# A change to a kernel

A Trainium2 kernel in raw Bass. Each change is traced through the code before it is run; then its result is given, and at the end why.

## The inputs

From the reference program:

~~~python
kernel_name = 'mk_conv_preact_d2_conv_nchw64_8ecc4f'
_drawn_inputs = setup_inputs
def setup_inputs(seed: int = 0):
    np.random.seed(seed)
    _w = jnp.asarray
    def _rec_inputs():
        import jax
        import jax.numpy as jnp
        _gk = jax.random.key(seed)
        x = -0.000125 + 0.9999 * jax.random.normal(jax.random.fold_in(_gk, 1), (8, 64, 256, 256), jnp.float32)
        return x
    x = _rec_inputs()
    def _L0_conv_setup():
        import jax, jax.numpy as jnp
        import numpy as np
        from jax import lax
        KERNEL = 3
        STRIDE = 1
        PADDING = 1
        DILATION = 1
        key = jax.random.key(seed)
        k1, k2, k3, k4, k5 = jax.random.split(key, 5)
        B, C, H, W = (8, 64, 256, 256)
        x = jax.random.normal(k1, (B, C, H, W), dtype=jnp.float32)
        depthwise_weights = jax.random.normal(k2, (C, 1, KERNEL, KERNEL), dtype=jnp.float32)
        pointwise_weights = jax.random.normal(k3, (C, C, 1, 1), dtype=jnp.float32)
        attention_weights = jax.random.normal(k4, (C, C), dtype=jnp.float32)
        global_attention_weight = jax.random.normal(k5, (C, C), dtype=jnp.float32)
        return {'x': x, 'depthwise_weights': depthwise_weights, 'pointwise_weights': pointwise_weights, 'attention_weights': attention_weights, 'global_attention_weight': global_attention_weight}
    _L0_conv_all = _L0_conv_setup()
    _L0_conv_in = {k: v for k, v in _L0_conv_all.items() if k in ('depthwise_weights', 'pointwise_weights', 'attention_weights', 'global_attention_weight', )}
    del _L0_conv_all
    def _L1_conv_setup():
        import jax, jax.numpy as jnp
        import numpy as np
        from jax import lax
        B, CIN, COUT, K, H, W = (32, 64, 64, 3, 160, 160)
        STRIDE, PAD = (1, 1)
        key = jax.random.key(seed)
        kx, kw = jax.random.split(key)
        x = jax.random.normal(kx, (B, CIN, H, W), dtype=jnp.float32)
        fan_in, fan_out = (CIN * K * K, COUT * K * K)
        std = float(np.sqrt(2.0 / (fan_in + fan_out)))
        w = jax.random.normal(kw, (COUT, CIN, K, K), dtype=jnp.float32) * std
        return {'x': x, 'w': w}
    _L1_conv_all = _L1_conv_setup()
    _L1_conv_in = {k: v for k, v in _L1_conv_all.items() if k in ('w', )}
    del _L1_conv_all
    return {
        "x": x,
        "L0_conv_depthwise_weights": _L0_conv_in["depthwise_weights"],
        "L0_conv_pointwise_weights": _L0_conv_in["pointwise_weights"],
        "L0_conv_attention_weights": _L0_conv_in["attention_weights"],
        "L0_conv_global_attention_weight": _L0_conv_in["global_attention_weight"],
        "L1_conv_w": _L1_conv_in["w"],
    }
def setup_inputs(seed=0):
    import zlib
    import numpy as np
    out = dict(_drawn_inputs(seed))
    spreads = {}
    factors = {}
    for name, (base, spread) in spreads.items():
        noise = np.random.default_rng([zlib.crc32(name.encode()), seed]).standard_normal(out[name].shape)
        drawn = base * np.exp(spread * noise) if base else spread * noise
        out[name] = jnp.asarray(drawn.astype(out[name].dtype))
    for name, factor in factors.items():
        out[name] = (out[name] * factor).astype(out[name].dtype)
    return out
~~~

## The kernel

This version passes the check below. Parts that the changes do not touch are left out, as marked.

~~~python
from contextlib import ExitStack
import concourse.bass as bass
import numpy as np
from concourse import mybir
F32 = mybir.dt.float32
F16 = mybir.dt.float16
I16 = mybir.dt.int16
I32 = mybir.dt.int32
ALU = mybir.AluOpType
ACT = mybir.ActivationFunctionType
AX = mybir.AxisListType
RMAX = bass.bass_isa.ReduceOp.max
ds = bass.ds
C = 64
G = 4
HOME = 5
RSTAT = 4
LEAD = 6
SLOTS = 16
PIECES = 16
EPS = 1e-5
PACK = 1536.0
MAGIC = 12582912.0
XSCALE = 64.0
WEXP = 2.0 ** 14
class Chunk:
    def __init__(self, v, off):
        self.i = 4 * v + off
        self.par = off % 2
        self.q = off % 4
        self.half = 2 * v + off // 2
    def at(self, *numbers):
        return isinstance(self.i, int) and self.i in numbers
def conv_preact(nc, x, att, gatt, pwT, dw, w1T, w1n, ident, same_group, members, out):
    NB, _, H, W = x.shape
    NP = H // 2
    NC = NP // G
    NH = NC // 2
    NS = NC - RSTAT
    HW = W // 2
    PW = W + 2
    HPW = HW + 2
    CE = G * W
    NPIECE = NC // PIECES if NC % PIECES == 0 else 1
    NPIECES = NC // NPIECE
# ... lines 46 to 48 left out
    x4 = x.rearrange("b c (q s) w -> b c q (s w)", s=G)
    def place(par, i):
        if isinstance(i, int) and i < HOME:
            return (par * HOME + i) * CE
        return (i + HOME) * CE
    def taken(par, ch):
        at = place(par, ch.i)
        if ch.at(0):
            return [(at, 0, G + 1)]
        if ch.at(HOME - 1):
            return [(at + W, 1, G - 1), (place(par, HOME), G, 1)]
        if ch.at(NC - 1):
            return [(at + W, 1, G - 1)]
        return [(at + W, 1, G)]
    def kept(ch):
        if ch.at(0):
            return [(SLOTS - 1, 0, 1), (0, 1, G)]
        return [(G * ch.q, 1, G - 1 if ch.at(NC - 1) else G)]
    def buf(ch, j):
        return G * ch.par + j
    HEAD = [(0, None), (1, 0), (None, 1), (None, 2), (2, 3), (None, 4), (None, 5), (3, 6), (None, 7), (4, 8),
            (None, 9), (5, 10), (None, 11), (6, 12), (7, 13), (8, 14), (9, 15)]
    LOOP = (4, 7)
    LAST = [(u - LEAD, u) for u in range(4 * LOOP[1], NC)] + [(a, None) for a in range(NC - LEAD, NC)]
    with ExitStack() as ctx:
        def sb(name, shape, dt):
            return ctx.enter_context(nc.sbuf_tensor(name, shape, dt))
        def sem(name):
            return ctx.enter_context(nc.semaphore(name))
        psA = ctx.enter_context(nc.psum_tensor("psA", [128, 2, CE], F32))
        psB = ctx.enter_context(nc.psum_tensor("psB", [128, 2, CE // 2], F32))
        psS = ctx.enter_context(nc.psum_tensor("psS", [128, 512], F32))
        ring = sb("ring", [128, (NC + HOME) * CE], F32)
        stats_x = sb("stats_x", [128, 2, CE], F32)
        xc = sb("xc", [128, 2 * G + 1, W], F32)
        xn = sb("xn", [128, 2 * G + 1, W], F16)
        xh = sb("xh", [128, SLOTS, PW], F16)
        xl = sb("xl", [128, SLOTS, PW], F16)
        sg = sb("sg", [128, 2 * G + 1, PW], F16)
# ... lines 88 to 97 left out
        dwt = sb("dwt", [128, 9], F32)
        xflat = xc[:].rearrange("p a w -> p (a w)")
        W0f = xflat[:, 0:768].rearrange("p (d k m) -> p d k m", d=3, k=4)
        W0t = xflat[:, 768:1536].rearrange("p (d k m) -> p d k m", d=3, k=4)
        rflat = rnd[:].rearrange("p a g w -> p (a g w)")
        w1m = rflat[:, 0:9 * C]
        attx, expd = (rflat[0:C, (9 + 2 * k) * C:(11 + 2 * k) * C].rearrange("p (a c) -> p a c", a=2)
                      for k in range(2))
        nflat = xn[:].rearrange("p a w -> p (a w)").bitcast(F32)
        pwt, idt, GT = (nflat[0:C, k * C:(k + 1) * C] for k in range(3))
        MT = nflat[:, 3 * C:4 * C]
        U2, soft = (nflat[0:C, k * C:(k + 2) * C].rearrange("p (a c) -> p a c", a=2) for k in (4, 6))
        w1t = pk[:].rearrange("p s w -> p (s w)")[:, 0:2 * 9 * C].bitcast(F32).rearrange("p (t c) -> p t c", t=9)
        w1s = suma[:].rearrange("p g w -> p (g w)").bitcast(F16)[:, 0:9 * C].rearrange("p (t c) -> p t c", t=9)
        magic = sb("magic", [128, 1], F32)
        wst = sb("wst", [128, 8], F32)
        aggr = sb("aggr", [128, 2], F32)
        aggr4 = sb("aggr4", [128, 2, 4], F32)
        st4 = sb("st4", [128, 3, 4], F32)
        st = sb("st", [128, 12], F32)
        early = sb("early_sqrt", [C, 1], F32)
        spare = sb("spare", [128, 1], F32)
        mean0 = sb("mean0", [128, 1], F32)
        rstd0 = sb("rstd0", [128, 1], F32)
        mean1 = sb("mean1", [128, 1], F32)
        nmean1 = sb("nmean1", [128, 1], F32)
        osc = sb("osc", [128, 1], F32)
        wmean = sb("wmean", [128, 1], F32)
        w_in = sem("w_in")
        piece_in = [sem(f"piece_in{p}") for p in range(NPIECES)]
        ld = [sem("ring_load_even"), sem("ring_load_odd")]
        lds = [sem("stats_load_even"), sem("stats_load_odd")]
        stored = [sem("store_even"), sem("store_odd")]
        chain = sem("vector_chain")
        stats_chain = sem("stats_chain")
        mean_chain = sem("mean_chain")
        pz = sem("pool_zeroed")
        exps = sem("exps")
        w1sign = sem("w1sign")
        prep_mm = sem("weight_matmuls")
        mt_rdy = sem("mt_ready")
        w0_blocks = sem("w0_blocks")
        abs_rdy = sem("abs_ready")
        amax_rdy = sem("amax_ready")
        scale_rdy = sem("scale_ready")
        w0_rdy = sem("w0_ready")
        amax_all = sem("amax_all")
        w_rdy = sem("weights_ready")
        gt_rdy = sem("gt_ready")
        u_rdy = sem("u_ready")
        bn_done = sem("bn_done")
        bnr_done = sem("bn_of_ring_done")
        xc_rdy = sem("xc_ready")
        xn_rdy = sem("xhigh_plain_ready")
        xh_rdy = sem("xhigh_ready")
        xl_rdy = sem("xlow_ready")
        a_mm = sem("a_products")
        a_post = sem("a_added")
        straight_left = sem("straight_left_bank")
        cross_left = sem("crossing_left_bank")
        sign_left = sem("crossing_left_signs")
        bank_turns = sem("bank_turns")
        sum_rdy = sem("sum_ready")
        avg_rdy = sem("avg_ready")
        mean1_rdy = sem("mean1_ready")
        sg_rdy = sem("signs_ready")
        pk_rdy = sem("packed_ready")
        b_mm = sem("b_products")
        rnd_rdy = sem("rounded_ready")
# ... lines 167 to 172 left out
        LO, HI = (0, C), (C, 128)
        block = ctx.enter_context(nc.Block())
        @block.sync
        def _(sp):
            def load_chunk(img, ch, freed=None):
                n = (img - 1) * NH + ch.half
                if not (isinstance(n, int) and n < 1):
                    sp.wait_ge(ld[ch.par], 32 * n)
                if freed is not None:
                    sp.wait_ge(stored[ch.par], 32 * freed)
                at = place(img % 2, ch.i)
                for r in range(2):
                    sp.dma_start(ring[64 * r:64 * r + 64, ds(at, CE)],
                                 xv[img, r, :, ds(ch.i * G, G), :]).then_inc(ld[ch.par], 16)
            def load_stats(img, ch):
                n = (img - 1) * NS + ch.i - RSTAT
                if not (isinstance(n, int) and n < 2):
                    sp.wait_ge(bn_done, n - 1)
                for r in range(2):
                    sp.dma_start(stats_x[64 * r:64 * r + 64, ch.par, :],
                                 x4[img, :, ds(2 * ch.i + r, 1), :]).then_inc(lds[ch.par], 16)
            def store_chunk(img, ch):
                sp.wait_ge(y_rdy, img * NC + ch.i + 1)
                n = img * NH + ch.half
                if not ch.at(0, 1):
                    sp.wait_ge(stored[ch.par], 32 * n)
                at = place(img % 2, ch.i)
                for r in range(2):
                    sp.dma_start(ov[img, r, :, ds(ch.i * G, G), :],
                                 ring[64 * r:64 * r + 64, ds(at, CE)]).then_inc(stored[ch.par], 16)
            def wait_stored(img, ch):
                sp.wait_ge(stored[ch.par], 32 * (img * NH + ch.half + 1))
            def load_piece(p):
                for r in range(2):
                    lo, hi = p * NPIECE, (p + 1) * NPIECE
                    for a, b in ((lo, min(hi, HOME)), (max(lo, HOME), hi)):
                        if a < b:
                            sp.dma_start(ring[64 * r:64 * r + 64, ds(place(0, a), (b - a) * CE)],
                                         xv[0, r, :, a * G:b * G, :]).then_inc(piece_in[p], 16)
            weights = ((attx[:, 0, :], att), (attx[:, 1, :], gatt), (pwt, pwT), (idt, ident),
                       (grp[:], same_group), (member[:], members), (dwt[0:C], dw), (dwt[C:128], dw),
                       (w1t[0:C], w1T), (w1t[C:128], w1T), (w1m[0:C, :], w1n), (w1m[C:128, :], w1n))
            for k, (dst, src) in enumerate(weights):
                sp.dma_start(dst, src).then_inc(w_in, 16)
                if k % 4 == 3:
                    load_piece(k // 4)
            for p in range(len(weights) // 4, NPIECES):
                load_piece(p)
            for i in range(HOME):
                load_chunk(1, Chunk(0, i))
            for i in range(RSTAT, 2 * RSTAT):
                load_stats(1, Chunk(0, i))
            with sp.Fori(2, NC // 4) as v:
                for q in range(4):
                    load_stats(1, Chunk(v, q))
            def turn(b, u, stats):
                if u.back2 is not None:
                    load_chunk(b + 1, u.back2, b * NH + u.back2.half + 1)
                if stats and u.ahead is not None:
                    load_stats(b + 2, u.ahead)
                if u.back1 is not None:
                    store_chunk(b, u.back1)
            class Around:
                def __init__(self, v, u):
                    static = isinstance(v, int)
                    self.back1 = Chunk(v, u - 1) if not static or u >= 1 else None
                    self.back2 = Chunk(v, u - 2) if not static or u - 2 >= HOME else None
                    self.ahead = Chunk(v, u - 6) if not static or u - 6 >= RSTAT + 2 else None
            def image(b, stats):
                if stats:
                    load_stats(b + 2, Chunk(0, RSTAT))
                    load_stats(b + 2, Chunk(0, RSTAT + 1))
                for u in range(4 * LOOP[0]):
                    turn(b, Around(0, u), stats)
                with sp.Fori(*LOOP) as v:
                    for q in range(4):
                        turn(b, Around(v, q), stats)
                for u in range(4 * LOOP[1], NC + 1):
                    turn(b, Around(0, u), stats)
                if stats:
                    load_stats(b + 2, Chunk(0, 27))
                load_chunk(b + 1, Chunk(0, NC - 1), (b + 1) * NH)
                if stats:
                    load_stats(b + 2, Chunk(0, 28))
                    load_stats(b + 2, Chunk(0, 29))
                    load_chunk(b + 2, Chunk(0, 0))
                    load_chunk(b + 2, Chunk(0, 1))
                    load_stats(b + 2, Chunk(0, 30))
                    load_stats(b + 2, Chunk(0, 31))
                    for i in range(2, HOME):
                        load_chunk(b + 2, Chunk(0, i))
            with sp.Fori(0, NB - 2) as b:
                image(b, True)
            image(NB - 2, False)
            for i in range(8):
                store_chunk(NB - 1, Chunk(0, i))
            with sp.Fori(2, NC // 4) as v:
                for q in range(4):
                    store_chunk(NB - 1, Chunk(v, q))
            wait_stored(NB - 1, Chunk(0, NC - 2))
            wait_stored(NB - 1, Chunk(0, NC - 1))
        @block.gpsimd
        def _(pool):
            for edge in (0, PW - 1):
                nc.gpsimd.memset(xh[:, :, edge:edge + 1], 0.0).then_inc(pz, 1)
                nc.gpsimd.memset(xl[:, :, edge:edge + 1], 0.0).then_inc(pz, 1)
                nc.gpsimd.memset(sg[:, :, edge:edge + 1], 0.0).then_inc(pz, 1)
            nc.gpsimd.memset(magic[:], MAGIC).then_inc(pz, 1)
            pool.wait_ge(amax_rdy, 1)
            nc.gpsimd.partition_all_reduce(wst[:, 1:2], wst[:, 0:1], 128, RMAX).then_inc(amax_all, 1)
            pool.wait_ge(w0_rdy, 2)
            nc.gpsimd.tensor_tensor(W0[:, 1], W0t, W0[:, 0], ALU.subtract).then_inc(w_rdy, 1)
            def low_part(img, ch):
                n = img * NC + ch.i
                pool.wait_ge(xn_rdy, n + 1)
                for slot, j, rows in kept(ch):
                    k = buf(ch, j)
                    ins = nc.gpsimd.tensor_tensor(xl[:, slot:slot + rows, 1:W + 1], xc[:, k:k + rows],
                                                  xn[:, k:k + rows], ALU.subtract)
                ins.then_inc(xl_rdy, 1)
            def image(img):
                for i in range(4):
                    low_part(img, Chunk(0, i))
                with pool.Fori(1, NC // 4 - 1) as v:
                    for q in range(4):
                        low_part(img, Chunk(v, q))
                for i in range(NC - 4, NC):
                    low_part(img, Chunk(0, i))
            image(0)
            with pool.Fori(0, NB - 1) as b:
                image(b + 1)
        @block.scalar
        def _(act):
            for k in range(2):
                act.wait_ge(chain, 4)
                nc.scalar.activation(expd[:, k, :], attx[:, k, :], ACT.Exp, bias=small[:, k, 1:2],
                                     accum_out=small[:, k, 2:3]).then_inc(exps, 1)
            act.wait_ge(w_in, 16 * 12)
            nc.scalar.activation(w1s, w1t, ACT.Sign).then_inc(w1sign, 1)
            act.wait_ge(exps, 2)
            nc.scalar.activation(early[:], small[:, 1, 2:3], ACT.Sqrt)
            act.wait_ge(w1sign, 1)
            for (p0, p1), rows in ((LO, (1, 0, 2)), (HI, (2, 1, 0))):
                for k, dy in enumerate(rows):
                    ins = nc.scalar.activation(W1[p0:p1, :, k, :], w1s[p0:p1, 3 * dy:3 * dy + 3, :], ACT.Copy)
            ins.then_inc(w_rdy, 1)
            act.wait_ge(mt_rdy, 1)
            for (p0, p1), rows in ((LO, (2, 1, 1, 0)), (HI, (1, 0, 2, 1))):
                for k, dy in enumerate(rows):
                    for dx in range(3):
                        ins = nc.scalar.activation(W0f[p0:p1, dx, k, :], MT[p0:p1, :], ACT.Copy,
                                                   scale=dwt[p0:p1, 3 * dy + dx:3 * dy + dx + 1])
            ins.then_inc(w0_blocks, 1)
            act.wait_ge(w0_blocks, 1)
            nc.scalar.activation(W0t, W0f, ACT.Abs).then_inc(abs_rdy, 1)
            act.wait_ge(scale_rdy, 1)
            nc.scalar.activation(W0t, W0f, ACT.Copy, scale=wst[:, 5:6]).then_inc(w0_rdy, 1)
            nc.scalar.activation(W0[:, 0], W0f, ACT.Copy, scale=wst[:, 5:6]).then_inc(w0_rdy, 1)
            act.wait_ge(pz, 7)
            def high_part(img, ch):
                n = img * NC + ch.i
                act.wait_ge(xc_rdy, n + 1)
                if not (isinstance(n, int) and n < 3):
                    act.wait_ge(a_mm, n - 2)
                k0 = buf(ch, 0 if ch.at(0) else 1)
                k1 = buf(ch, G if ch.at(NC - 1) else G + 1)
                nc.scalar.activation(xn[:, k0:k1], xc[:, k0:k1], ACT.Copy).then_inc(xn_rdy, 1)
                for (i0, i1), (o0, o1) in ((LO, HI), (HI, LO)):
                    for slot, j, rows in kept(ch):
                        k = buf(ch, j)
                        ins = nc.scalar.activation(xh[o0:o1, slot:slot + rows, 1:W + 1], xc[i0:i1, k:k + rows],
                                                   ACT.Copy)
                ins.then_inc(xh_rdy, 1)
            def signs(img, ch):
                n = img * NC + ch.i
                if ch.at(0):
                    act.wait_ge(mean1_rdy, img + 1)
                elif not ch.at(1):
                    act.wait_ge(pk_rdy, n - 1)
                for at, j, rows in taken(img % 2, ch):
                    k = buf(ch, j)
                    ins = nc.scalar.activation(sg[:, k:k + rows, 1:W + 1], ring[:, ds(at, rows * W)], ACT.Sign,
                                               bias=nmean1[:, 0:1])
                ins.then_inc(sg_rdy, 1)
            def round_b(img, ch):
                n = img * NC + ch.i
                act.wait_ge(b_mm, n + 1)
                if not ch.at(0, 1):
                    act.wait_ge(y_rdy, n - 1)
                nc.scalar.activation(rnd[:, ch.par], psB[:, ch.par], ACT.Identity, bias=magic[:, 0:1],
                                     scale=1.0 / PACK).then_inc(rnd_rdy, 1)
            def square_root(img):
                act.wait_ge(var_rdy, img + 1)
                nc.scalar.activation(st[:, 6:7], st[:, 5:6], ACT.Sqrt).then_inc(sqrt_rdy, 1)
            square_root(0)
            for i in range(4):
                high_part(0, Chunk(0, i))
            with act.Fori(1, NC // 4 - 1) as v:
                for q in range(4):
                    high_part(0, Chunk(v, q))
            for i in range(NC - 4, NC):
                high_part(0, Chunk(0, i))
            square_root(1)
            high_part(1, Chunk(0, 0))
            def steps(b, order):
                for (a, u), (a1, u1) in zip(order, order[1:]):
                    if u1 is not None and u1 > 0:
                        signs(b, Chunk(0, u1))
                    if a1 is not None and a1 > 1:
                        high_part(b + 1, Chunk(0, a1))
                    if u is not None:
                        round_b(b, Chunk(0, u))
            def image(b, stats):
                high_part(b + 1, Chunk(0, 1))
                signs(b, Chunk(0, 0))
                steps(b, HEAD + [(4 * LOOP[0] - LEAD, 4 * LOOP[0])])
                with act.Fori(*LOOP) as v:
                    for q in range(4):
                        signs(b, Chunk(v, q + 1))
                        high_part(b + 1, Chunk(v, q - LEAD + 1))
                        round_b(b, Chunk(v, q))
                steps(b, LAST)
                if stats:
                    square_root(b + 2)
                    high_part(b + 2, Chunk(0, 0))
            with act.Fori(0, NB - 2) as b:
                image(b, True)
            image(NB - 2, False)
            last = NB - 1
            signs(last, Chunk(0, 0))
            for u in range(4):
                signs(last, Chunk(0, u + 1))
                round_b(last, Chunk(0, u))
            with act.Fori(1, NC // 4 - 1) as v:
                for q in range(4):
                    signs(last, Chunk(v, q + 1))
                    round_b(last, Chunk(v, q))
            for u in range(NC - 4, NC):
                if u < NC - 1:
                    signs(last, Chunk(0, u + 1))
                round_b(last, Chunk(0, u))
        @block.tensor
        def _(pe):
# ... lines 416 to 421 left out
            def mean_average(count):
                pe.wait_ge(sum_rdy, count)
                pe.matmul(psS[:, 0:1], grp[:], st[:, 0:1], start=True, stop=True).then_inc(avg_rdy, 1)
            def gather_stats(img):
                pe.wait_ge(aggr_rdy, img + 1)
                pe.matmul(psS[:, 0:8], grp[:], aggr4[:].rearrange("p a k -> p (a k)"), start=True,
                          stop=True).then_inc(gath_rdy, 1)
            def columns(ch, first, pairs, width):
                slot = (G * ch.q + first - 1) % SLOTS
                cut = min(pairs, SLOTS - slot)
                out = [(slot, cut, 0, cut * width)]
                if cut < pairs:
                    out.append((0, pairs - cut, cut * width, pairs * width))
                return out
            def above_of(ch, g):
                if ch.at(0) and g == 0:
                    return [(SLOTS - 1, 1, W, 2 * W)]
                return columns(ch, 2 * g - 1, 2, W)
            def below_of(ch, g):
                below = columns(ch, 2 * g + 1, 2, W)
                if ch.at(NC - 1) and g == 1:
                    return [(below[0][0], 1, 0, W)]
                return below
            def piece(out0, src0, bank, weights, src, places, width, start, stop):
                for k, (slot, rows, c0, c1) in enumerate(places):
                    mm = pe.matmul(bank[out0:out0 + C, c0:c1], weights[src0:src0 + C, :],
                                   src[src0:src0 + C, slot:slot + rows, width[0]:width[0] + width[1]],
                                   start=start and k == 0, stop=stop and k + 1 == len(places))
                return mm
            def pair(cross, bank, src, dx, width, low, high, start, stop):
                piece(0, C if cross else 0, bank, low[0], src, low[1], (dx, width), start, stop)
                return piece(C, 0 if cross else C, bank, high[0], src, high[1], (dx, width), start, stop)
            def own(ch, g, part, dx, cross, start, stop=False):
                high = part < 2
                src = xh if high else xl
                at = columns(ch, 2 * g, 2, W)
                blk = 0 if high else 2
                wt = W0[:, part % 2, dx]
                return pair(cross, psA[:, ch.par, 2 * W * g:2 * W * g + 2 * W], src, dx, W,
                            (wt[:, blk, :], at), (wt[:, blk + 1, :], at), start, stop)
            def beside(ch, g, part, dx, stop=False):
                bank = psA[:, ch.par, 2 * W * g:2 * W * g + 2 * W]
                wt = W0[:, part % 2, dx]
                if part < 2:
                    return pair(False, bank, xh, dx, W, (wt[:, 3, :], above_of(ch, g)),
                                (wt[:, 2, :], below_of(ch, g)), False, stop)
                return pair(True, bank, xl, dx, W, (wt[:, 1, :], above_of(ch, g)),
                            (wt[:, 0, :], below_of(ch, g)), False, stop)
            def sign_own(ch, dx, cross, start, stop=False):
                at = columns(ch, 0, G, HW)
                return pair(cross, psB[:, ch.par], pk, dx, HW, (W1[:, dx, 0, :], at), (W1[:, dx, 1, :], at),
                            start, stop)
            def sign_beside(ch, dx):
                above = columns(ch, -1, G, HW)
                if ch.at(0):
                    above = [(SLOTS - 1, 1, HW, 2 * HW), (0, 2, 2 * HW, G * HW)]
                below = columns(ch, 1, G, HW)
                if ch.at(NC - 1):
                    below = [(below[0][0], G - 1, 0, (G - 1) * HW)]
                return pair(True, psB[:, ch.par], pk, dx, HW, (W1[:, dx, 2, :], above), (W1[:, dx, 2, :], below),
                            False, False)
            def bank_free(sem, count):
                pe.wait_ge(sem, count)
                pe.sem_inc(bank_turns, 1)
            def straight(img, a, u, k):
                n = None if a is None else img * NC + a.i
                if a is not None and k < 30:
# ... lines 489 to 491 left out
                    if j == 12 and g == 0:
                        pe.wait_ge(xl_rdy, n + 1)
                        pe.sem_inc(bank_turns, 1)
                    if j < 6:
# ... lines 496 to 510 left out
            def crossing(img, a, u, k):
                n = None if a is None else img * NC + a.i
                if a is not None and (k < 12 or 18 <= k < 30):
# ... lines 514 to 516 left out
                    if k == 6:
                        pe.wait_ge(xl_rdy, n + 1)
                        pe.sem_inc(bank_turns, 1)
                    if j < 6:
# ... lines 521 to 534 left out
            def step(img, a, u, between=None):
                if a is not None:
                    n = img * NC + a.i
                    pe.wait_ge(xh_rdy, n + 1)
                    if not (isinstance(n, int) and n < 2):
                        pe.wait_ge(a_post, n - 1)
                    pe.sem_inc(bank_turns, 1)
                for k in range(33):
# ... lines 543 to 550 left out
                    if between is not None and k == 14:
                        between()
            def steps(b, order, stats):
                for a, u in order:
                    between = None
                    if a == 0:
                        between = lambda: mean_average(b + 1)
                    if a == NC - 2 and stats:
                        between = lambda: gather_stats(b + 2)
                    step(b + 1, None if a is None else Chunk(0, a), None if u is None else Chunk(0, u), between)
# ... lines 561 to 567 left out
            for i in range(NC - 4, NC):
                step(0, Chunk(0, i), None, (lambda: gather_stats(1)) if i == NC - 2 else None)
            def image(b, stats):
                steps(b, HEAD, False)
                with pe.Fori(*LOOP) as v:
                    for q in range(4):
                        step(b + 1, Chunk(v, q - LEAD), Chunk(v, q))
                steps(b, LAST, stats)
# ... lines 576 to 587 left out
        def _(dve):
            done = [0]
            def link(ins):
                done[0] += 1
                ins.then_inc(chain, 1)
                dve.wait_ge(chain, done[0])
            def bn_tuples(src, s):
                for g in range(CE // 512):
                    ins = nc.vector.bn_stats(bnt[:, ds(2 * s + g, 1), :].rearrange("p a s -> p (a s)"),
                                             src[:, 512 * g:512 * g + 512])
                return ins
            def stats_piece(p):
                lo, hi = p * NPIECE, (p + 1) * NPIECE
                dve.wait_ge(piece_in[p], 32 * (2 if lo < HOME < hi else 1))
                for i in range(lo, hi):
                    at = place(0, i)
                    ins = bn_tuples(ring[:, at:at + CE], i)
                return ins
# ... lines 606 to 613 left out
            for k in range(2):
                link(nc.vector.reciprocal(small[:, k, 3:4], small[:, k, 2:3]))
                ins = nc.vector.tensor_scalar(soft[:, k, :], expd[:, k, :], small[:, k, 3:4], None, ALU.mult)
            ins.then_inc(gt_rdy, 1)
            stats_piece(3)
            dve.wait_ge(prep_mm, 1)
# ... lines 620 to 634 left out
            dve.wait_ge(amax_all, 1)
            link(nc.vector.tensor_scalar(wst[:, 2:3], wst[:, 1:2], 1e-30, None, ALU.max))
            link(nc.vector.tensor_scalar(wst[:, 3:4].bitcast(I32), wst[:, 2:3].bitcast(I32), 0x7F800000, None,
                                         ALU.bitwise_and))
            link(nc.vector.reciprocal(wst[:, 4:5], wst[:, 3:4]))
            nc.vector.tensor_scalar(wst[:, 5:6], wst[:, 4:5], WEXP, None, ALU.mult).then_inc(scale_rdy, 1)
            nc.vector.tensor_scalar(osc[:], wst[:, 3:4], 1.0 / (WEXP * XSCALE), None, ALU.mult)
            for p in range(8, NPIECES):
                ins = stats_piece(p)
            class Steps:
                def __init__(self, sem, each, img, k=0):
                    self.sem, self.count = sem, img * each + k
                def link(self, ins):
                    self.count = self.count + 1
                    ins.then_inc(self.sem, 1)
                    dve.wait_ge(self.sem, self.count)
            STATS_STEPS = 14
            def landed(img, ch):
                dve.wait_ge(ld[ch.par], 32 * ((img - 1) * NH + ch.half + 1))
            def stats_chunk(img, ch):
                if ch.at(*range(RSTAT)):
                    landed(img, ch)
                    at = place(img % 2, ch.i)
                    bn_tuples(ring[:, ds(at, CE)], ch.i).then_inc(bnr_done, 1)
                    return
                dve.wait_ge(lds[ch.par], 32 * ((img - 1) * (NS // 2) + ch.half - RSTAT // 2 + 1))
                bn_tuples(stats_x[:, ch.par, :], ch.i).then_inc(bn_done, 1)
            def stats_parts(img):
                steps = Steps(stats_chain, STATS_STEPS, img)
                if not (isinstance(img, int) and img == 0):
                    dve.wait_ge(bn_done, img * NS)
                    dve.wait_ge(bnr_done, img * RSTAT)
                nc.vector.memset(spare[:], 0.0)
                steps.link(nc.vector.bn_aggr(aggr[:], bnt[:].rearrange("p n s -> p (n s)")))
                nc.vector.tensor_scalar(aggr4[:, 0, :], member[:], aggr[:, 0:1], None, ALU.mult)
                nc.vector.tensor_scalar(aggr4[:, 1, :], member[:], aggr[:, 1:2], None,
                                        ALU.mult).then_inc(aggr_rdy, 1)
            def stats_of_group(img):
                dve.wait_ge(gath_rdy, img + 1)
                steps = Steps(stats_chain, STATS_STEPS, img, 1)
                steps.link(nc.vector.reduce_sum(st[:, 1:2], psS[:, 0:4], AX.X))
                steps.link(nc.vector.tensor_scalar(st[:, 2:3], st[:, 1:2], 0.25, None, ALU.mult))
                steps.link(nc.vector.tensor_scalar(st4[:, 0, :], psS[:, 0:4], st[:, 2:3], None, ALU.subtract))
                steps.link(nc.vector.tensor_tensor(st4[:, 1, :], st4[:, 0, :], st4[:, 0, :], ALU.mult))
                steps.link(nc.vector.tensor_tensor(st4[:, 2, :], st4[:, 1, :], psS[:, 4:8], ALU.add))
                steps.link(nc.vector.reduce_sum(st[:, 3:4], st4[:, 2, :], AX.X))
                nc.vector.tensor_scalar(st[:, 5:6], st[:, 3:4], 0.25, EPS, ALU.mult, ALU.add).then_inc(var_rdy, 1)
                if not (isinstance(img, int) and img == 0):
                    dve.wait_ge(xc_rdy, img * NC)
                steps.link(nc.vector.tensor_copy(mean0[:], st[:, 2:3]))
                dve.wait_ge(sqrt_rdy, img + 1)
                steps.link(nc.vector.reciprocal(st[:, 7:8], st[:, 6:7]))
                steps.link(nc.vector.tensor_tensor(st[:, 8:9], st[:, 5:6], st[:, 7:8], ALU.mult))
                steps.link(nc.vector.tensor_tensor(st[:, 9:10], st[:, 8:9], st[:, 7:8], ALU.mult))
                steps.link(nc.vector.tensor_scalar(st[:, 10:11], st[:, 9:10], -0.5, 1.5, ALU.mult, ALU.add))
                steps.link(nc.vector.tensor_tensor(st[:, 11:12], st[:, 10:11], st[:, 7:8], ALU.mult))
                steps.link(nc.vector.tensor_scalar(rstd0[:], st[:, 11:12], XSCALE, None, ALU.mult))
            def sum_of_x1(img):
                dve.wait_ge(a_post, (img + 1) * NC)
                nc.vector.reduce_sum(st[:, 0:1], acc[:], AX.X).then_inc(sum_rdy, 1)
            def mean_of_x1(img):
                dve.wait_ge(avg_rdy, img + 1)
                steps = Steps(mean_chain, 1, img)
                steps.link(nc.vector.tensor_scalar(mean1[:], psS[:, 0:1], 1.0 / (4 * NP * W), None, ALU.mult))
                nc.vector.tensor_scalar(nmean1[:], mean1[:], -1.0, None, ALU.mult).then_inc(mean1_rdy, 1)
            def normalise(img, ch):
                n = img * NC + ch.i
                if not (isinstance(img, int) and img == 0):
                    landed(img, ch)
                    if not ch.at(NC - 1):
                        landed(img, ch.next)
                if not (isinstance(n, int) and n < 2):
                    dve.wait_ge(xh_rdy, n - 1)
                    dve.wait_ge(xl_rdy, n - 1)
                for at, j, rows in taken(img % 2, ch):
                    k = buf(ch, j)
                    ins = nc.vector.tensor_scalar(xc[:, k:k + rows], ring[:, ds(at, rows * W)], mean0[:, 0:1],
                                                  rstd0[:, 0:1], ALU.subtract, ALU.mult)
                ins.then_inc(xc_rdy, 1)
            def add_layer0(img, ch):
                dve.wait_ge(a_mm, img * NC + ch.i + 1)
                here = ring[:, ds(place(img % 2, ch.i), CE)]
                nc.vector.scalar_tensor_tensor(out=here, in0=psA[:, ch.par, :], scalar=osc[:, 0:1], in1=here,
                                               op0=ALU.mult, op1=ALU.add,
                                               accum_out=acc[:, ds(ch.i, 1)]).then_inc(a_post, 1)
            def pack(img, ch):
                n = img * NC + ch.i
                if not ch.at(0, 1, 2):
                    dve.wait_ge(b_mm, n - 2)
                dve.wait_ge(sg_rdy, n + 1)
                for slot, j, rows in kept(ch):
                    k = buf(ch, j)
                    ins = nc.vector.scalar_tensor_tensor(out=pk[:, slot:slot + rows], in0=sg[:, k:k + rows, HW:PW],
                                                         scalar=PACK, in1=sg[:, k:k + rows, 0:HPW], op0=ALU.mult,
                                                         op1=ALU.add)
                ins.then_inc(pk_rdy, 1)
            def add_layer1(img, ch):
                n = img * NC + ch.i
                here = ring[:, ds(place(img % 2, ch.i), CE)].rearrange("p (s w) -> p s w", s=G)
                if not ch.at(0):
                    dve.wait_ge(y_rdy, n)
                dve.wait_ge(rnd_rdy, n + 1)
                sumb = rnd[:, ch.par].bitcast(I16)[:, :, 0:2 * HW:2]
                nc.vector.scalar_tensor_tensor(out=suma[:], in0=sumb, scalar=-PACK,
                                               in1=psB[:, ch.par, 0:G * HW].rearrange("p (s w) -> p s w", s=G),
                                               op0=ALU.mult, op1=ALU.add).then_inc(suma_rdy, 1)
                nc.vector.scalar_tensor_tensor(out=here[:, :, HW:W], in0=sumb, scalar=wmean[:, 0:1],
                                               in1=here[:, :, HW:W], op0=ALU.mult, op1=ALU.add)
                dve.wait_ge(suma_rdy, n + 1)
                nc.vector.scalar_tensor_tensor(out=here[:, :, 0:HW], in0=suma[:], scalar=wmean[:, 0:1],
                                               in1=here[:, :, 0:HW], op0=ALU.mult,
                                               op1=ALU.add).then_inc(y_rdy, 1)
            def chunk(i, v=0):
                ch = Chunk(v, i)
                ch.next = Chunk(v, i + 1)
                return ch
            link(ins)
            stats_parts(0)
            stats_of_group(0)
            dve.wait_ge(w_rdy, 2)
            def first(i, v, ring_chunk=None):
                if not (isinstance(v, int) and i == 0):
                    add_layer0(0, chunk(i - 1, v))
                if not (isinstance(v, int) and i == NC - 1):
                    normalise(0, chunk(i + 1, v))
                if ring_chunk is not None:
                    stats_chunk(1, chunk(ring_chunk))
                if not isinstance(v, int) or 1 <= i <= NC - 4:
                    stats_chunk(1, chunk(i + 3, v))
# ... lines 764 to 775 left out
            normalise(1, chunk(0))
            def step(b, a0, a1, u1, u0, taken_stats):
                if a0 is not None:
                    add_layer0(b + 1, a0)
                if a1 is not None:
                    normalise(b + 1, a1)
                if u0 is not None:
                    add_layer1(b, u0)
                if u1 is not None:
                    pack(b, u1)
                for k in taken_stats:
                    stats_chunk(b + 2, k)
            def statics(b, order, of):
                for (a0, u0), (a, u), (a1, u1) in zip(order, order[1:], order[2:]):
                    step(b, *(None if i is None else chunk(i) for i in (a0, a1, u1, u0)),
                         [chunk(k) for k in of.get((a, u), ())])
                    if a == NC - 3 and of:
                        stats_parts(b + 2)
                    if a == NC - 2 and of:
                        stats_of_group(b + 2)
            STATS = {(u - LEAD, u): (u - 7,) for u in range(12, NC)}
            STATS |= {(26, None): (25, 26), (27, None): (27, 28), (28, None): (29, 30, 0), (29, None): (31, 1, 2, 3)}
            def image(b, stats):
                of = STATS if stats else {}
                add_layer0(b, chunk(NC - 1))
                sum_of_x1(b)
                normalise(b + 1, chunk(1))
                mean_of_x1(b)
                if stats:
                    stats_chunk(b + 2, chunk(RSTAT))
                pack(b, chunk(0))
                u = 4 * LOOP[0]
                statics(b, HEAD + [(u - LEAD, u)], of)
                with dve.Fori(*LOOP) as v:
                    for q in range(4):
                        step(b, chunk(q - LEAD - 1, v), chunk(q - LEAD + 1, v), chunk(q + 1, v), chunk(q - 1, v),
                             [chunk(q - 7, v)] if stats else [])
                u = 4 * LOOP[1]
                statics(b, [(u - LEAD - 1, u - 1)] + LAST + [(None, None)], of)
                if stats:
                    normalise(b + 2, chunk(0))
# ... lines 817 to 835 left out
def kernel(x, L0_conv_depthwise_weights, L0_conv_pointwise_weights, L0_conv_attention_weights,
# ... lines 837 to 855 left out
    args = [nc.dram_tensor(k, v.shape, F32, kind="ExternalInput").ap() for k, v in arrays.items()]
    out = nc.dram_tensor("out_y", arrays["in_x"].shape, F32, kind="ExternalOutput").ap()
# ... lines 858 to 861 left out
~~~

## The check

Each version is built for the chip and then run in the instruction-level simulator with its race detector on. The run must end, and the outputs must be finite and agree with the reference within bounds. A version can fail by a data race, a semaphore race, a deadlock, NaN or inf, wrong values, a read of memory that it has not written, or a refusal by the build. The simulator fills memory that was never written with NaN and refuses most reads of bytes that still belong to an earlier tile. The race detector takes semaphore waits and drains, with what follows from them, as order. Queue order serves between TensorE's matmuls and transposes, except in the row-tile case below; on another engine it does not order a compute instruction's write after an earlier compute instruction's read, whatever the distance. It also counts as data races, when nothing orders them, two engines on one PSUM bank and 32-partition quadrant, reads included; two matmuls from different row tiles of one tiling mode into one bank and quadrant; and two Pool instructions in which different Q7 cores both read or both write the same 16 partitions, the cores being counted from each operand's start partition. A wait on an engine's compute instruction covers its earlier compute instructions. Most reads of SBUF or PSUM bytes last written under another tensor's name are refused, padding included.

## Change 1, to the kernel above

~~~diff
--- before.py
+++ after.py
@@ -121,6 +121,7 @@
         rstd0 = sb("rstd0", [128, 1], F32)
         mean1 = sb("mean1", [128, 1], F32)
         nmean1 = sb("nmean1", [128, 1], F32)
+        shift0 = sb("shift0", [128, 1], F32)
         osc = sb("osc", [128, 1], F32)
         wmean = sb("wmean", [128, 1], F32)
         w_in = sem("w_in")
@@ -148,6 +149,7 @@
         bn_done = sem("bn_done")
         bnr_done = sem("bn_of_ring_done")
         xc_rdy = sem("xc_ready")
+        norm_rdy = sem("norm_ready")
         xn_rdy = sem("xhigh_plain_ready")
         xh_rdy = sem("xhigh_ready")
         xl_rdy = sem("xlow_ready")
@@ -226,12 +228,12 @@
                 for q in range(4):
                     load_stats(1, Chunk(v, q))
             def turn(b, u, stats):
+                if u.back1 is not None:
+                    store_chunk(b, u.back1)
+                if stats and u.ahead is not None:
+                    load_stats(b + 2, u.ahead)
                 if u.back2 is not None:
                     load_chunk(b + 1, u.back2, b * NH + u.back2.half + 1)
-                if stats and u.ahead is not None:
-                    load_stats(b + 2, u.ahead)
-                if u.back1 is not None:
-                    store_chunk(b, u.back1)
             class Around:
                 def __init__(self, v, u):
                     static = isinstance(v, int)
@@ -285,6 +287,7 @@
             def low_part(img, ch):
                 n = img * NC + ch.i
                 pool.wait_ge(xn_rdy, n + 1)
+                pool.wait_ge(xc_rdy, n + 1)
                 for slot, j, rows in kept(ch):
                     k = buf(ch, j)
                     ins = nc.gpsimd.tensor_tensor(xl[:, slot:slot + rows, 1:W + 1], xc[:, k:k + rows],
@@ -329,20 +332,39 @@
             nc.scalar.activation(W0t, W0f, ACT.Copy, scale=wst[:, 5:6]).then_inc(w0_rdy, 1)
             nc.scalar.activation(W0[:, 0], W0f, ACT.Copy, scale=wst[:, 5:6]).then_inc(w0_rdy, 1)
             act.wait_ge(pz, 7)
+            def landed(img, ch):
+                act.wait_ge(ld[ch.par], 32 * ((img - 1) * NH + ch.half + 1))
             def high_part(img, ch):
                 n = img * NC + ch.i
-                act.wait_ge(xc_rdy, n + 1)
+                if ch.at(0):
+                    act.wait_ge(norm_rdy, img + 1)
+                if not (isinstance(img, int) and img == 0):
+                    landed(img, ch)
+                    if not ch.at(NC - 1):
+                        landed(img, ch.next)
+                if not (isinstance(n, int) and n < 2):
+                    act.wait_ge(xl_rdy, n - 1)
                 if not (isinstance(n, int) and n < 3):
                     act.wait_ge(a_mm, n - 2)
-                k0 = buf(ch, 0 if ch.at(0) else 1)
-                k1 = buf(ch, G if ch.at(NC - 1) else G + 1)
-                nc.scalar.activation(xn[:, k0:k1], xc[:, k0:k1], ACT.Copy).then_inc(xn_rdy, 1)
+                for at, j, rows in taken(img % 2, ch):
+                    k = buf(ch, j)
+                    ins = nc.scalar.activation(xn[:, k:k + rows], ring[:, ds(at, rows * W)], ACT.Identity,
+                                               bias=shift0[:, 0:1], scale=rstd0[:, 0:1])
+                ins.then_inc(xn_rdy, 1)
                 for (i0, i1), (o0, o1) in ((LO, HI), (HI, LO)):
-                    for slot, j, rows in kept(ch):
-                        k = buf(ch, j)
-                        ins = nc.scalar.activation(xh[o0:o1, slot:slot + rows, 1:W + 1], xc[i0:i1, k:k + rows],
-                                                   ACT.Copy)
+                    for at, j, rows in taken(img % 2, ch):
+                        for slot, j0, rows0 in kept(ch):
+                            r0, r1 = max(j, j0), min(j + rows, j0 + rows0)
+                            if r0 < r1:
+                                ins = nc.scalar.activation(xh[o0:o1, slot + r0 - j0:slot + r1 - j0, 1:W + 1],
+                                                           ring[i0:i1, ds(at + (r0 - j) * W, (r1 - r0) * W)],
+                                                           ACT.Identity, bias=shift0[i0:i1, 0:1],
+                                                           scale=rstd0[i0:i1, 0:1])
                 ins.then_inc(xh_rdy, 1)
+            def chunk(i, v=0):
+                ch = Chunk(v, i)
+                ch.next = Chunk(v, i + 1)
+                return ch
             def signs(img, ch):
                 n = img * NC + ch.i
                 if ch.at(0):
@@ -365,36 +387,36 @@
                 act.wait_ge(var_rdy, img + 1)
                 nc.scalar.activation(st[:, 6:7], st[:, 5:6], ACT.Sqrt).then_inc(sqrt_rdy, 1)
             square_root(0)
-            for i in range(4):
-                high_part(0, Chunk(0, i))
-            with act.Fori(1, NC // 4 - 1) as v:
+            for i in range(8):
+                high_part(0, chunk(i))
+            with act.Fori(2, NC // 4 - 1) as v:
                 for q in range(4):
-                    high_part(0, Chunk(v, q))
+                    high_part(0, chunk(q, v))
             for i in range(NC - 4, NC):
-                high_part(0, Chunk(0, i))
+                high_part(0, chunk(i))
             square_root(1)
-            high_part(1, Chunk(0, 0))
+            high_part(1, chunk(0))
             def steps(b, order):
                 for (a, u), (a1, u1) in zip(order, order[1:]):
                     if u1 is not None and u1 > 0:
                         signs(b, Chunk(0, u1))
                     if a1 is not None and a1 > 1:
-                        high_part(b + 1, Chunk(0, a1))
+                        high_part(b + 1, chunk(a1))
                     if u is not None:
                         round_b(b, Chunk(0, u))
             def image(b, stats):
-                high_part(b + 1, Chunk(0, 1))
+                high_part(b + 1, chunk(1))
                 signs(b, Chunk(0, 0))
                 steps(b, HEAD + [(4 * LOOP[0] - LEAD, 4 * LOOP[0])])
                 with act.Fori(*LOOP) as v:
                     for q in range(4):
                         signs(b, Chunk(v, q + 1))
-                        high_part(b + 1, Chunk(v, q - LEAD + 1))
+                        high_part(b + 1, chunk(q - LEAD + 1, v))
                         round_b(b, Chunk(v, q))
                 steps(b, LAST)
                 if stats:
                     square_root(b + 2)
-                    high_part(b + 2, Chunk(0, 0))
+                    high_part(b + 2, chunk(0))
             with act.Fori(0, NB - 2) as b:
                 image(b, True)
             image(NB - 2, False)
@@ -681,6 +703,7 @@
                 nc.vector.tensor_scalar(st[:, 5:6], st[:, 3:4], 0.25, EPS, ALU.mult, ALU.add).then_inc(var_rdy, 1)
                 if not (isinstance(img, int) and img == 0):
                     dve.wait_ge(xc_rdy, img * NC)
+                    dve.wait_ge(xh_rdy, img * NC)
                 steps.link(nc.vector.tensor_copy(mean0[:], st[:, 2:3]))
                 dve.wait_ge(sqrt_rdy, img + 1)
                 steps.link(nc.vector.reciprocal(st[:, 7:8], st[:, 6:7]))
@@ -689,6 +712,8 @@
                 steps.link(nc.vector.tensor_scalar(st[:, 10:11], st[:, 9:10], -0.5, 1.5, ALU.mult, ALU.add))
                 steps.link(nc.vector.tensor_tensor(st[:, 11:12], st[:, 10:11], st[:, 7:8], ALU.mult))
                 steps.link(nc.vector.tensor_scalar(rstd0[:], st[:, 11:12], XSCALE, None, ALU.mult))
+                nc.vector.tensor_scalar(shift0[:], mean0[:], rstd0[:, 0:1], -1.0, ALU.mult,
+                                        ALU.mult).then_inc(norm_rdy, 1)
             def sum_of_x1(img):
                 dve.wait_ge(a_post, (img + 1) * NC)
                 nc.vector.reduce_sum(st[:, 0:1], acc[:], AX.X).then_inc(sum_rdy, 1)
@@ -704,7 +729,6 @@
                     if not ch.at(NC - 1):
                         landed(img, ch.next)
                 if not (isinstance(n, int) and n < 2):
-                    dve.wait_ge(xh_rdy, n - 1)
                     dve.wait_ge(xl_rdy, n - 1)
                 for at, j, rows in taken(img % 2, ch):
                     k = buf(ch, j)
~~~

### Trace

**Step 1. The hunks in order.**
- New SBUF tensor `shift0` [128,1] fp32, 4 bytes per partition.
- New semaphore `norm_rdy`.
- SP `turn`: the order load_chunk, load_stats, store_chunk becomes store_chunk, load_stats, load_chunk. It touches `ld`, `lds`, `stored`, `y_rdy`, `bn_done`, `stats_x` and `ring`.
- Pool `low_part`: gains `pool.wait_ge(xc_rdy, n + 1)`.
- ScalarE `high_part`: reads `ring` with `rstd0` and `shift0` in place of `xc`. It waits on `norm_rdy`, `ld` and `xl_rdy`, and no longer on `xc_rdy`.
- ScalarE callers: a `chunk` helper supplies `ch.next`, and image 0 is unrolled to 8 chunks.
- VectorE `stats_of_group`: gains a wait on `xh_rdy`, and writes `shift0` with an increment of `norm_rdy`.
- VectorE `normalise`: loses its wait on `xh_rdy`.

Sizes: H = W = 256, NP = 128, NC = 32, NH = 16, HOME = 5.

**Step 2. `shift0` and `norm_rdy`.** Who writes `shift0` before the first read? `nc.vector.tensor_scalar(shift0[:], mean0[:], rstd0[:, 0:1], -1.0, ...)` follows the `steps.link` calls on `mean0` and `rstd0`, and each of those is waited for. It gives -mean·rstd, so `Identity` with scale `rstd0` equals (x-mean)·rstd up to fp32 rounding. ScalarE reads it after `act.wait_ge(norm_rdy, img + 1)` on chunk 0. For the next image, VectorE rewrites `mean0`, `rstd0` and `shift0` only after `dve.wait_ge(xh_rdy, img * NC)`, which covers every earlier ScalarE read. Operands are SBUF fp32 per-partition scalars, with partition ranges matching the inputs. This closes.

**Step 3. ScalarE reading `ring` in image 0.** `landed` is skipped for img 0. Do the bytes exist? VectorE waits on each `piece_in` in `stats_piece` before `stats_parts(0)`, so `norm_rdy` ≥ 1 follows all pieces. Chunk 4 is the one whose next row jumps to `place(par, HOME)`. It is static in `for i in range(8)`, so `ch.at(HOME - 1)` holds. The symbolic loop starts at chunk 8. This closes.

**Step 4. In-place add against the new read.** `add_layer0` overwrites chunk n of `ring` after `a_mm` ≥ n+1. The product of chunk n waits `xh_rdy` n+1, and that increment sits on the last activation of high_part(n). High_part(n) reads rows 1..3 of chunk n and row 0 of chunk n+1, so chunk n is last read by high_part(n). The write is ordered after it.

**Step 5. `xn` and `xc` reuse.** `xn` has two parities. High_part(n) waits `xl_rdy` ≥ n-1, which is low_part(n-2) done, before rewriting that parity. In the chunk steps `xc` is now read only by Pool, and `normalise` keeps `xl_rdy` n-1. The setup view `MT` lies in `xn`, and ScalarE's own reads of it must be finished before the first `xn` write. `act.wait_ge(w0_blocks, 1)` finishes them. Pool reads `xc` after the new `xc_rdy` wait. These close.

**Step 6. Does the `xh_rdy` wait in `stats_of_group` block?** For img 1 it needs `xh_rdy` 32. Image 0's high_part(31) precedes `square_root(1)` on ScalarE and needs `a_mm` 29 and `xl_rdy` 30. Some of VectorE's image-0 sequence is left out, but the main-image form has `stats_of_group` at a = 30, after add_layer0(29) and normalise(31). Those suffice, and `var_rdy` is incremented before the wait. No cycle is visible there.

**Step 7. The SP reorder: can a load now sit behind a store that depends on it?** Take b = 0. Before the images, SP loads image 1's chunks 0..4 (`for i in range(HOME)`). Chunks 5 to 30 come from `turn`, through `back2 = Chunk(v, u - 2)` when u-2 ≥ HOME. Thus chunk 5 belongs to turn u = 7, which is in the static part (u < 16).

Turn 7 now runs:
- `store_chunk(b, u.back1)` with back1 = 6, which begins `sp.wait_ge(y_rdy, img * NC + ch.i + 1)`, so `y_rdy` ≥ 7;
- then load_stats of chunk 1? `ahead` needs u-6 ≥ 6, so there is none;
- then load_chunk(1, chunk 5).

`y_rdy` 7 is incremented by add_layer1(0, 6) on VectorE. Its position follows from `statics`, which zips triples of HEAD. The triple with u0 = 6 is (3,6), (None,7), (4,8). The call is step(0, a0=3, a1=4, u1=8, u0=6), in this order: add_layer0(1,3), normalise(1,4), add_layer1(0,6), pack(0,8).

normalise(1,4) runs `landed(img, ch)` and, as 4 is not NC-1, `landed(img, ch.next)`. For chunk 5, par = 1 and half = 2, so the wait is `ld` odd ≥ 32·(0 + 2 + 1) = 96.

**Step 8. Could the odd load semaphore reach 96 some other way?** Odd loads of image 1 issued before turn 7 are chunks 1 and 3, two DMAs of 16 each: 64. Turns 0..6 have u-2 < 5, so `back2` is None. Piece loads of image 0 increment `piece_in`, not `ld`. Hence 64 is the ceiling while SP stands at turn 7's store.

VectorE stands at `ld` odd ≥ 96 inside normalise(1,4), with `y_rdy` at 6 from add_layer1(0,5) in the preceding triple (None,5), (3,6), (None,7). SP stands at `y_rdy` ≥ 7. Each wait needs the other engine's later instruction.

In the earlier order, load_chunk(1,5) came first in turn 7 and needed only the earlier odd loads and the store of chunk 5, issued in turn 6 after `y_rdy` 6. That order let chunk 5 land before add_layer1(0,6) was needed.

**Step 9. ScalarE joins the cycle.** High_part(1,4) also waits for chunk 5 through `landed(img, ch.next)`, and ScalarE's round_b(0,7) follows it. That only adds another blocked engine. No other engine issues ring loads, so nothing breaks the cycle.

**Step 10. Later trips.** In the loop, a = u-6: the step that adds layer 1 to chunk u-1 normalises chunk u-5, needing chunk u-4, loaded in turn u-2. That has slack. The head, where the distance between a and u is only 4 at (4,8), is where the order fails, and it lies before the loop.

**Step 11. Weighing.** The arithmetic move to ScalarE appears ordered at the places traced. The circular wait between SP turn 7 and VectorE's normalise(1,4) depends on no timing, and is met in the first trip of the image loop. The forecast is that the version stops there: a deadlock.

Verdict before the run: it deadlocks (chance of passing: 3 in 100).

### Result

The version deadlocked.

~~~text
DeadlockException: Deadlock detected!
simulate(): machine quiescent with 5 timeline(s) still parked — deadlock:
  Core 0: DVE waits for SP, SP waits for DVE.
  The program has branches, so an instruction said to be still to come may never run.
  Core 0: DVE is stuck at I-14076 (EventSemaphore, just before kernel.py:735): ring_load_odd (Sem118) is 64 and must be >= 96. SP I-449 (DMACopy, kernel.py:187) would add 16, but comes 7 instructions after I-15850, where SP is stuck; 43 more instructions would add to it.
  Core 0: SP is stuck at I-15850 (FusedRegOps, just before kernel.py:203): y_ready (Sem161) is 6 and must be >= 7. DVE I-13910 (TensorScalarPtr, kernel.py:768) adds 1 on each pass of its loop, and DVE is stuck in that loop at I-14076; 63 more instructions would add to it.
  Core 0: ACT is stuck at I-2641 (RegisterAlu, just before kernel.py:351): ring_load_odd (Sem118) is 64 and must be >= 96. SP I-449 (DMACopy, kernel.py:187) would add 16, but comes 7 instructions after I-15850, where SP is stuck; 43 more instructions would add to it.
  Core 0: PL is stuck at I-2156 (EventSemaphore, just before kernel.py:293): xhigh_plain_ready (Sem144) is 36 and must be >= 37. ACT I-2472 (Activation, kernel.py:351) adds 1 on each pass of its loop, and ACT is stuck in that loop at I-2641; 46 more instructions would add to it.
  Core 0: PE is stuck at I-6109 (EventSemaphore, just before kernel.py:469): xhigh_ready (Sem145) is 36 and must be >= 37. ACT I-2480 (Activation, kernel.py:359) adds 1 on each pass of its loop, and ACT is stuck in that loop at I-2641; 46 more instructions would add to it.
~~~

## Trying a fix

Steps 7 and 8 found it: VectorE and ScalarE need `ring_load_odd` 96 while it is 64, and SP needs `y_ready` 7 while it is 6. Moving `load_chunk` behind `store_chunk` in `turn` caused this. The load must come first; the store may stay before `load_stats`.

~~~diff
--- before.py
+++ after.py
@@ -229,10 +229,10 @@
                     load_stats(1, Chunk(v, q))
             def turn(b, u, stats):
+                if u.back2 is not None:
+                    load_chunk(b + 1, u.back2, b * NH + u.back2.half + 1)
                 if u.back1 is not None:
                     store_chunk(b, u.back1)
                 if stats and u.ahead is not None:
                     load_stats(b + 2, u.ahead)
-                if u.back2 is not None:
-                    load_chunk(b + 1, u.back2, b * NH + u.back2.half + 1)
             class Around:
                 def __init__(self, v, u):
~~~

Turn 7 now issues chunk 5 once chunk 5's store from turn 6 has landed, so `normalise(1,4)` can pass before `y_ready` 7. Stats chunk u-6 still follows the store of chunk u-1, but VectorE consumes it one step after `add_layer1` of that chunk. The remaining risk is a fault in ScalarE's new reads of `ring`, which the deadlock kept from running past the head; their waits look sufficient. Chance of passing: 88 in 100.

The patched version passed the check.

The run confirms that the deadlock is gone, and that ScalarE's reads of `ring` and the store before `load_stats` pass; it was not on a chip. The patch cures the fault by putting the load before the store in every turn that loads, though "The load must come first" is needed only in turn 7 of each image. "consumes it one step after" misses stats chunk 26, consumed in the same step as `add_layer1` of chunk 31, still after it.

## Why change 1 failed

Each queue meets its waits in program order, so a load that another engine needs may not stand behind a wait that can be met only once that load has landed. The rule comes from the code. Before the change, the load led the turn and waited only for the earlier odd loads and chunk 5's store. A chip would hang too: the Trainium skill's page on debugging hangs lists an unsatisfiable set of semaphore waits as a cause.

The trace in hindsight. The forecast of a deadlock was right, and steps 7 and 8 decided it. Step 10's slack in the loop holds on a recount, and the head has slack again after (4, 8): normalise(1, 5) is met with u0 = 8 and needs chunk 6, whose load in turn 8 would need nothing of VectorE later than add_layer1(0, 7).

Step 3 rested partly on left-out lines for the `stats_piece` calls, and step 6 for image 0's order; the failing run got past all of image 0's layer 0, so the added `xh_rdy` wait did not block there. The patched version keeps the arithmetic moved to ScalarE, and its pass bears out steps 2 to 5 as far as the check goes.

To carry over. When a load and a store swap places on one queue, list what the store waits for and check whether that producer first needs the load now behind it. Walk the unrolled head pair by pair, since the look-ahead there can be shorter than in the loop.
